# A change to a kernel

A Trainium2 kernel in raw Bass. Each change is traced through the code before it is run; then its result is given, and at the end why.

## The inputs

From the reference program:

~~~python
kernel_name = 'mk_rec_standalone_d1_rec_r8_4cb43b'
~~~

The reference program's inputs, by name, type and shape:

~~~text
r_inputs: float32 [2048, 51, 128]
L0_rec_gru_W: float32 [128, 384]
L0_rec_gru_U: float32 [128, 384]
L0_rec_gru_b: float32 [2, 384]
L0_rec_att_W1: float32 [512, 128]
L0_rec_att_b1: float32 [128]
L0_rec_att_W2: float32 [128, 64]
L0_rec_att_b2: float32 [64]
L0_rec_att_W3: float32 [64, 1]
L0_rec_att_b3: float32 [1]
L0_rec_au_Wu: float32 [128, 128]
L0_rec_au_bu: float32 [128]
L0_rec_au_Uu: float32 [128, 128]
L0_rec_au_Wr: float32 [128, 128]
L0_rec_au_br: float32 [128]
L0_rec_au_Ur: float32 [128, 128]
L0_rec_au_Wc: float32 [128, 128]
L0_rec_au_bc: float32 [128]
L0_rec_au_Uc: float32 [128, 128]
L0_rec_bn_gamma: float32 [256]
L0_rec_bn_beta: float32 [256]
L0_rec_bn_mean: float32 [256]
L0_rec_bn_var: float32 [256]
L0_rec_d_W1: float32 [256, 256]
L0_rec_d_b1: float32 [256]
L0_rec_d_W2: float32 [256, 128]
L0_rec_d_b2: float32 [128]
L0_rec_f_W: float32 [128, 1]
L0_rec_f_b: float32 [1]
~~~

## The kernel

This version passes the check below. Parts that the changes do not touch are left out, as marked.

~~~python
from contextlib import ExitStack
import concourse.bass as bass
from concourse import mybir
ALU = mybir.AluOpType
ACT = mybir.ActivationFunctionType
F32 = mybir.dt.float32
F16 = mybir.dt.float16
I32 = mybir.dt.int32
P = 128
H = P // 2
CH = 512
NC = 4
LEAKY = 0.0003
BN_EPS = 0.001
RSQRT_MAGIC = float(0x5F3759DF)
NEWTON = 4
B_XH, B_A1, B_HH, B_R, B_A2, B_GHH, B_Z, B_GXH = range(8)
B_SCORE, B_GR, B_GU = B_R, B_R, B_Z
B_PAIR = (B_XH, B_A2)
B_R0, B_Z0, B_XH0 = (B_R, B_A2), (B_Z, B_GHH), (B_XH, B_HH)
B_NEWS = (B_GXH, B_A1, B_XH, B_A2)
B_HC = B_GHH
B_D1 = ((B_HH, B_A1), (B_R, B_A2), (B_Z, B_GHH), (B_HH, B_A1))
B_D2, B_F = (B_XH, B_GXH), (B_R, B_A2)
W_Z, W_R, W_H, U_Z, U_R, U_H, A_HS, A_HN, A_2, GW_U, GW_R, GW_C, GU_U, GU_R, GU_C = range(15)
NW = 15
def columns(widths):
    at, out = 0, {}
    for name, n in widths:
        out[name] = slice(at, at + n)
        at += n
    return out, at
PACK_GRU, N_GRU = columns([("W", 3 * P), ("b", 6)])
PACK_STATE, N_STATE = columns([("U", 3 * P)])
PACK_ATT, N_ATT = columns([("W1b", P), ("W1c", P), ("W1a_W1d", 2 * P), ("W2", H), ("w3_row", H), ("w3", 1),
                           ("b1", 1), ("b2", 1), ("b3", 1)])
PACK_REST, N_REST = columns([("gated", 6 * P), ("b_gated", 3), ("gamma", 2), ("beta", 2), ("mean", 2), ("var", 2),
                             ("D1", 4 * P), ("D2", 2 * P), ("F", 1), ("b_d1", 2), ("b_d2", 1), ("b_f", 1)])
def rec_kernel(nc, xs, pack_gru, pack_state, pack_att, pack_rest, out):
    T = xs.shape[0] - 1
    NB = xs.shape[2]
    assert NB == NC * CH and xs.shape[1] == P
    ITEMS = NC * T
    LAG = 10
    HIST = 3 * NC
    LOOP_LO = 4 * NC
    LOOP_HI = ITEMS - NC
    LAST = ITEMS + LAG + 1
    TILED = 5
    SCORED = TILED + NC
    FIRST_SCORED = SCORED - 1
    EARLY = LAG + NC
    LOW_DVE = 2
    WARM = 10
    SPLIT_X, SPLIT_G = LAG - 2, LAG + 2
    assert (LOOP_HI - LOOP_LO) % HIST == 0
    def has(item):
        return 0 <= item < ITEMS
    def pairs_of(low):
        return low % NC == TILED % NC and has(low - TILED)
    def score_of(low):
        return low in (FIRST_SCORED, LAST_SCORED) or (low % NC == SCORED % NC and NC <= low - SCORED < ITEMS - NC)
    def paired(n):
        return n - (TILED - NC)
    def scored(n):
        if isinstance(n, int) and n in (FIRST_SCORED, LAST_SCORED):
            return NC if n == FIRST_SCORED else ITEMS
        return n - (SCORED - NC)
    def att_bank(item):
        return B_GXH if isinstance(item, int) and item < 2 * NC and item % 2 == 0 else B_A1
    LAST_SCORED = ITEMS - NC + SCORED - 2
    with ExitStack() as ctx:
        def sb(name, shape, dt=F32):
            return ctx.enter_context(nc.sbuf_tensor(name, shape, dt))
        def sem(name):
            return ctx.enter_context(nc.semaphore(name))
        p_gru = sb("p_gru", [P, N_GRU])
        p_state = sb("p_state", [P, N_STATE])
        p_att = sb("p_att", [P, N_ATT])
        p_rest = sb("p_rest", [P, N_REST])
        w_hi = sb("w_hi", [P, NW, P], F16)
        w_lo = sb("w_lo", [P, NW, P], F16)
        w2_scaled = sb("w2_scaled", [P, H])
        w1_news = sb("w1_news", [P, P])
        w3_abs = sb("w3_abs", [P, H])
        w3_col = sb("w3_col", [P, 4])
        w3_pair = sb("w3_pair", [P, H], F16)
        b_att2 = sb("b_att2", [P, 1])
# ... lines 89 to 118 left out
        score_rows = nc.dram_tensor("score_rows", (NC, CH), F32, kind="Internal").ap()
# ... lines 120 to 129 left out
        ps = ctx.enter_context(nc.psum_tensor("ps", [P, 8, CH], F32))
# ... lines 131 to 140 left out
        prep = sem("prep")
        b_ready = sem("b_ready")
        gru_half, gru_split = sem("gru_half"), sem("gru_split")
        state_half, state_split = sem("state_half"), sem("state_split")
        att_half, att_split = sem("att_half"), sem("att_split")
        w2_half, w2_split = sem("w2_half"), sem("w2_split")
        gated_half, gated_split = sem("gated_half"), sem("gated_split")
        bn_ready = sem("bn_ready")
        news_pe, c_ready = sem("news_pe"), sem("c_ready")
        xhi_ready, xlo_ready = sem("xhi_ready"), sem("xlo_ready")
        r_pe, hh_pe, z_pe, xh_pe = sem("r_pe"), sem("hh_pe"), sem("z_pe"), sem("xh_pe")
        r_ready, z_ready, hc_ready = sem("r_ready"), sem("z_ready"), sem("hc_ready")
# ... lines 153 to 157 left out
        a1_pe, a1p_ready, a1hi_ready, a1lo_ready = sem("a1_pe"), sem("a1p_ready"), sem("a1hi_ready"), sem("a1lo_ready")
        a2_pe, a2p_ready = [sem(f"a2_pe{p}") for p in range(2)], [sem(f"a2p_ready{p}") for p in range(2)]
        a2hi_ready, a2lo_ready = [sem(f"a2hi_ready{p}") for p in range(2)], [sem(f"a2lo_ready{p}") for p in range(2)]
        score_pe, s_ready = sem("score_pe"), sem("s_ready")
        rows_stored, score_landed = sem("rows_stored"), sem("score_landed")
        gr_pe, ghh_pe, gxh_pe, gu_pe = sem("gr_pe"), sem("ghh_pe"), sem("gxh_pe"), sem("gu_pe")
        gr_ready, gu_ready, gc_ready = sem("gr_ready"), sem("gu_ready"), sem("gc_ready")
        gt1_ready, gt2_ready, gus_ready = sem("gt1_ready"), sem("gt2_ready"), sem("gus_ready")
        gd_ready, ge_ready, g_ready = sem("gd_ready"), sem("ge_ready"), sem("g_ready")
# ... lines 167 to 174 left out
            def load_x(step, c):
                return sp.dma_start(x32[:, c, :], xs[step, :, c * CH:(c + 1) * CH])
            def load_news(c):
                sp.dma_start(news[:, c, :], xs[T, :, c * CH:(c + 1) * CH]).then_inc(news_landed[c], 16)
# ... lines 179 to 186 left out
            def load_step(step, c):
                sp.wait_ge(xlo_ready, 4 * step + (c - 3))
                load_x(step, c).then_inc(x_landed[c], 16)
            def spread_scores(scored, used, stored):
                sp.wait_ge(s_ready, scored)
                if used is not None:
                    sp.wait_ge(gus_ready, used)
                sp.dma_start(score_rows[:, :], s_rows[0:P:P // NC, :]).then_inc(rows_stored, 16)
                sp.wait_ge(rows_stored, stored)
                sp.dma_start(score[:, :, :], score_rows.partition_broadcast(P)).then_inc(score_landed, 16)
# ... lines 197 to 225 left out
            def state_news(item, count):
                c, k = item % NC, item % 2
                if isinstance(item, int) and item < NC:
                    pool.wait_ge(news_landed[c], 16)
                pool.wait_ge(h_ready, count)
                g.tensor_tensor(hn[:, k, :], h32[:, c, :], news[:, c, :], ALU.mult).then_inc(hn_ready, 1)
            def state_news_low(item, count):
                k = item % 2
                pool.wait_ge(hnhi_ready, count)
                g.tensor_tensor(hn_lo[:, k, :], hn[:, k, :], hn_hi[:, k, :], ALU.subtract).then_inc(hnlo_ready, 1)
            def state_low(item, count):
                c = item % NC
                pool.wait_ge(hhi_ready, count)
                g.tensor_tensor(h_lo[:, item % HIST, :], h32[:, c, :], h_hi[:, item % HIST, :], ALU.subtract).then_inc(hlo_ready, 1)
            def input_low(item, count):
                c = item % NC
                pool.wait_ge(xhi_ready, count)
                g.tensor_tensor(x_lo[:, c, :], x32[:, c, :], x_hi[:, c, :], ALU.subtract).then_inc(xlo_ready, 1)
            def split_state():
                hi = w_hi[:, U_Z:U_Z + 3, :].rearrange("p k m -> p (k m)")
                lo = w_lo[:, U_Z:U_Z + 3, :].rearrange("p k m -> p (k m)")
                pool.wait_ge(state_landed, 16)
                g.tensor_copy(hi, p_state[:, :]).then_inc(state_half, 1)
                pool.wait_ge(state_half, 1)
                g.tensor_tensor(lo, p_state[:, :], hi, ALU.subtract).then_inc(state_split, 1)
            def early(low):
                if low + 2 >= NC + 2:
                    if low == NC:
                        pool.wait_ge(xlo_ready, NC + 2)
                    input_low(low + 2, low + 3)
                if has(low - LAG - 1):
                    gated_share(low - LAG - 1, low - LAG, NC)
                if has(low - 1):
                    state_news(low - 1, low)
                    state_low(low - 1, low)
                    state_news_low(low - 1, low)
            def gated_share(item, count, step_count):
                pool.wait_ge(gu_ready, count)
                pool.wait_ge(score_landed, 4 * step_count)
                g.tensor_tensor(gus[:, item % 2, :], gu[:, item % 2, :], score[:, item % NC, :], ALU.mult).then_inc(gus_ready, 1)
# ... lines 266 to 271 left out
                def at(lag):
                    return s0 + (off - lag + 1)
                def landed(lag):
                    return 4 * (s0 + (off - lag - (low - lag) % NC)) + 16
# ... lines 276 to 305 left out
        def _(act):
# ... lines 307 to 310 left out
            def reset_first(c):
                act.wait_ge(r_pe, c + 1)
                a.activation(r[:, c % 2, :], ps[:, B_R0[c % 2], :], ACT.Sigmoid, bias=b_zr[:, 1:2]).then_inc(r_ready, 1)
            def candidate_first(c):
                act.wait_ge(t2_ready, c + 1)
                a.activation(hc[:, c % 2, :], t[:, c % 2, :], ACT.Tanh, bias=b_h).then_inc(hc_ready, 1)
            def update_first(c):
                act.wait_ge(z_pe, c + 1)
                a.activation(ps[:, B_Z0[c % 2], :], ps[:, B_Z0[c % 2], :], ACT.Sigmoid, bias=b_keep[:, 0:1],
                             scale=-1.0).then_inc(z_ready, 1)
            def state_high(item, count):
                act.wait_ge(h_ready, count)
                a.activation(h_hi[:, item % HIST, :], h32[:, item % NC, :], ACT.Copy).then_inc(hhi_ready, 1)
            def state_news_high(item, count):
                act.wait_ge(hn_ready, count)
                a.activation(hn_hi[:, item % 2, :], hn[:, item % 2, :], ACT.Copy).then_inc(hnhi_ready, 1)
            def relu_1_high(item, count):
                act.wait_ge(a1p_ready, count)
                a.activation(a1_hi[:, item % NC, :], ps[:, att_bank(item), :], ACT.Relu).then_inc(a1hi_ready, 1)
            def news_part(c):
                act.wait_ge(news_pe, c + 1)
                a.activation(c_news[:, c, :], ps[:, B_NEWS[c], :], ACT.Identity,
                             bias=p_att[:, PACK_ATT["b1"]]).then_inc(c_ready, 1)
            def input_high(item, landed, freed):
                c = item % NC
                act.wait_ge(x_landed[c], landed)
                if freed is not None:
                    act.wait_ge(z_pe, freed)
                a.activation(x_hi[:, c, :], x32[:, c, :], ACT.Copy).then_inc(xhi_ready, 1)
            def first_high(c):
                input_high(c, 16, None)
            def second_high(c):
                input_high(NC + c, 32, c + 1)
            def split_gated_high(k):
                act.wait_ge(rest_landed, 16)
                hi = w_hi[:, GW_U + 3 * k:GW_U + 3 * k + 3, :].rearrange("p k m -> p (k m)")
                a.activation(hi, p_rest[:, PACK_REST["gated"]][:, 3 * k * P:(3 * k + 3) * P], ACT.Copy).then_inc(gated_half, 1)
            first_high(0)
            first_high(1)
# ... lines 350 to 358 left out
            candidate_first(1)
            state_high(0, 1)
            update_first(2)
            reset_first(3)
            candidate_first(2)
            second_high(0)
            state_news_high(0, 1)
            state_high(1, 2)
            update_first(3)
            candidate_first(3)
            act.wait_ge(att_landed, 16)
            news_part(0)
            state_high(2, 3)
            state_news_high(1, 2)
            news_part(1)
            second_high(1)
            relu_1_high(0, 1)
            news_part(2)
            act.wait_ge(a1_pe, 1)
            state_news_high(2, 3)
            second_high(2)
            def relu_2(p, count):
                act.wait_ge(a2_pe[p], count)
                a.activation(ps[:, B_PAIR[p], :], ps[:, B_PAIR[p], :], ACT.Relu, bias=b_att2[:, 0:1]).then_inc(a2p_ready[p], NC)
            def high_2(p, count):
                act.wait_ge(a2p_ready[p], count)
                a.activation(a2_hi[:, p, :], ps[:, B_PAIR[p], :], ACT.Copy).then_inc(a2hi_ready[p], NC)
            def score_rows_of(count, stored):
                act.wait_ge(score_pe, count)
                if stored is not None:
                    act.wait_ge(rows_stored, stored)
                a.activation(s_rows[:, :], ps[:, B_SCORE, :], ACT.Sigmoid,
                             bias=p_att[:, PACK_ATT["b3"]]).then_inc(s_ready, NC)
            def early(low):
                if score_of(low - 1):
                    score_rows_of(scored(low - 1), None)
                if pairs_of(low - 1):
                    relu_2(0, paired(low - 1))
                    high_2(0, paired(low - 1))
                if has(low - LAG - 1):
                    act.wait_ge(gxh_pe, low - LAG)
                    a.activation(ps[:, B_GXH, :], ps[:, B_GXH, :], ACT.Tanh, bias=b_gated[:, 2:3]).then_inc(gc_ready, 1)
                act.wait_ge(r_pe, low + 1)
                a.activation(r[:, low % 2, :], ps[:, B_R, :], ACT.Sigmoid, bias=b_zr[:, 1:2]).then_inc(r_ready, 1)
                state_high(low - 1, low)
                if pairs_of(low - 1):
                    relu_2(1, paired(low - 1))
                    high_2(1, paired(low - 1))
                if has(low - LAG):
                    act.wait_ge(gu_pe, low - LAG + 1)
                    a.activation(gu[:, (low - LAG) % 2, :], ps[:, B_GU, :], ACT.Sigmoid, bias=b_gated[:, 0:1]).then_inc(gu_ready, 1)
                if low == NC:
                    news_part(3)
                    act.wait_ge(a1_pe, 2)
                    state_news_high(3, 4)
                    relu_1_high(1, 2)
                else:
                    state_news_high(low - 1, low)
                    relu_1_high(low - 2, low - 1)
                act.wait_ge(t2_ready, low + 1)
                a.activation(ps[:, B_HC, :], t[:, low % 2, :], ACT.Tanh, bias=b_h).then_inc(hc_ready, 1)
                act.wait_ge(z_pe, low + 1)
                a.activation(ps[:, B_Z, :], ps[:, B_Z, :], ACT.Sigmoid, bias=b_zr[:, 0:1]).then_inc(z_ready, 1)
                if low == NC:
                    relu_1_high(2, 3)
                if has(low - LAG - 3):
                    act.wait_ge(g_ready, low - LAG - 2)
                    a.activation(g_hi[:, (low - LAG - 3) % NC, :], g32[:, (low - LAG - 3) % NC, :], ACT.Copy).then_inc(ghi_ready, 1)
                input_high(low + 3, 16 * ((low + 3) // NC + 1), low)
                if low == SPLIT_X:
                    split_gated_high(0)
                if low == SPLIT_G:
                    split_gated_high(1)
            def slot(s0, off):
                low = off + (s0 if isinstance(s0, int) else LOOP_LO)
                def at(lag):
                    return s0 + (off - lag + 1)
                def late(lag):
                    return s0 + (off - lag + 1 - NC)
# ... lines 438 to 442 left out
                if has(low - LAG - 1):
                    if low - LAG - 1 < NC:
                        act.wait_ge(gxh_pe, at(LAG + 1))
                        a.activation(ps[:, B_GXH, :], ps[:, B_GXH, :], ACT.Tanh, bias=b_gated[:, 2:3]).then_inc(gc_ready, 1)
                    else:
                        act.wait_ge(gt2_ready, late(LAG + 1))
# ... lines 449 to 491 left out
            def head_1(c):
                for k in range(2):
                    act.wait_ge(d1_pe, 2 * c + k + 1)
                    a.activation(y1p[:, c % 2, k, :], ps[:, B_D1[c][k], :], ACT.Identity,
                                 bias=b_d1[:, k:k + 1]).then_inc(y1p_ready, 1)
            def head_2(c):
                act.wait_ge(d2_pe, c + 1)
                a.activation(y2p[:, c % 2, :], ps[:, B_D2[c % 2], :], ACT.Identity, bias=b_d2).then_inc(y2p_ready, 1)
            def head_out(c):
                act.wait_ge(f_pe, c + 1)
                a.activation(y[0:1, c, :], ps[0:1, B_F[c % 2], :], ACT.Sigmoid, bias=b_f).then_inc(y_ready, 1)
            for c in range(NC + 3):
                if c < NC:
# ... lines 505 to 510 left out
        def _(dve):
            v = nc.vector
            def split(lo, src, half, ready):
                n = src.shape[1] // P
                hi_part = w_hi[:, lo:lo + n, :].rearrange("p k m -> p (k m)")
                lo_part = w_lo[:, lo:lo + n, :].rearrange("p k m -> p (k m)")
                v.tensor_copy(hi_part, src).then_inc(half, 1)
                dve.wait_ge(half, 1)
                v.tensor_tensor(lo_part, src, hi_part, ALU.subtract).then_inc(ready, 1)
            def split_gated_low(k):
                hi = w_hi[:, GW_U + 3 * k:GW_U + 3 * k + 3, :].rearrange("p k m -> p (k m)")
                lo = w_lo[:, GW_U + 3 * k:GW_U + 3 * k + 3, :].rearrange("p k m -> p (k m)")
                dve.wait_ge(gated_half, k + 1)
                v.tensor_tensor(lo, p_rest[:, PACK_REST["gated"]][:, 3 * k * P:(3 * k + 3) * P], hi, ALU.subtract).then_inc(gated_split, 1)
            w1_state = p_att[:, PACK_ATT["W1a_W1d"]]
            def prepare_att_1():
                w1a, w1b, w1c = w1_state[:, 0:P], p_att[:, PACK_ATT["W1b"]], p_att[:, PACK_ATT["W1c"]]
                dve.wait_ge(att_landed, 16)
                v.tensor_tensor(w1_news[:, :], w1b, w1c, ALU.add).then_inc(prep, 1)
                v.tensor_tensor(w1a, w1a, w1b, ALU.subtract).then_inc(prep, 1)
            def split_att_1_high():
                dve.wait_ge(prep, 2)
                v.tensor_copy(w_hi[:, A_HS:A_HS + 2, :].rearrange("p k m -> p (k m)"), w1_state).then_inc(att_half, 1)
            def split_att_1_low():
                hi, lo = (w[:, A_HS:A_HS + 2, :].rearrange("p k m -> p (k m)") for w in (w_hi, w_lo))
                dve.wait_ge(att_half, 1)
                v.tensor_tensor(lo, w1_state, hi, ALU.subtract).then_inc(att_split, 1)
            def prepare_att_2():
                w3, w3_row = p_att[:, PACK_ATT["w3"]], p_att[:, PACK_ATT["w3_row"]]
                v.scalar_tensor_tensor(out=w3_abs[:, :], in0=w3_row, scalar=-1.0, in1=w3_row,
                                       op0=ALU.mult, op1=ALU.max).then_inc(prep, 1)
                v.tensor_scalar(w3_col[:, 0:1], w3, 0.0, None, ALU.is_gt).then_inc(prep, 1)
                v.tensor_scalar(w3_col[:, 1:2], w3, 0.0, None, ALU.is_lt).then_inc(prep, 1)
                v.scalar_tensor_tensor(out=w3_col[:, 3:4], in0=w3, scalar=-1.0, in1=w3,
                                       op0=ALU.mult, op1=ALU.max).then_inc(prep, 1)
                v.memset(w3_pair[:, :], 0.0).then_inc(prep, 1)
                dve.wait_ge(prep, 7)
                v.tensor_tensor(w2_scaled[:, :], p_att[:, PACK_ATT["W2"]], w3_abs[:, :], ALU.mult).then_inc(prep, 1)
                v.tensor_tensor(w3_col[:, 2:3], w3_col[:, 0:1], w3_col[:, 1:2], ALU.subtract).then_inc(prep, 1)
                v.tensor_tensor(b_att2[:, :], p_att[:, PACK_ATT["b2"]], w3_col[:, 3:4], ALU.mult).then_inc(prep, 1)
                dve.wait_ge(prep, 10)
                v.tensor_scalar(w3_pair[0:H, 0:H // 2], ones[0:H, 0:H // 2], w3_col[0:H, 2:3], None, ALU.mult).then_inc(prep, 1)
                v.tensor_scalar(w3_pair[H:P, H // 2:H], ones[H:P, 0:H // 2], w3_col[H:P, 2:3], None, ALU.mult).then_inc(prep, 1)
                v.tensor_copy(w_hi[:, A_2, 0:H], w2_scaled[:, :]).then_inc(w2_half, 1)
                dve.wait_ge(w2_half, 1)
                v.tensor_tensor(w_lo[:, A_2, 0:H], w2_scaled[:, :], w_hi[:, A_2, 0:H], ALU.subtract).then_inc(w2_split, 1)
            def low_2(p, count):
                dve.wait_ge(a2hi_ready[p], count)
                v.tensor_tensor(a2_lo[:, p, :], ps[:, B_PAIR[p], :], a2_hi[:, p, :], ALU.subtract).then_inc(a2lo_ready[p], NC)
            def attention_1_news(item, count):
                dve.wait_ge(a1_pe, count)
                v.tensor_tensor(ps[:, att_bank(item), :], c_news[:, item % NC, :], ps[:, att_bank(item), :], ALU.add).then_inc(a1p_ready, 1)
            def attention_1_low(item, count):
                k = item % NC
                dve.wait_ge(a1hi_ready, count)
                v.scalar_tensor_tensor(out=a1_lo[:, k, :], in0=ps[:, att_bank(item), :], scalar=0.0,
                                       in1=a1_hi[:, k, :], op0=ALU.max, op1=ALU.subtract).then_inc(a1lo_ready, 1)
            def gated_difference(item, count):
                dve.wait_ge(gc_ready, count)
                v.tensor_tensor(ps[:, B_GXH, :], ps[:, B_GXH, :], g32[:, item % NC, :], ALU.subtract).then_inc(gd_ready, 1)
            def gated_step(item, count):
                dve.wait_ge(gd_ready, count)
                dve.wait_ge(gus_ready, count)
                v.tensor_tensor(ps[:, B_GXH, :], ps[:, B_GXH, :], gus[:, item % 2, :], ALU.mult).then_inc(ge_ready, 1)
            def gated_state(item, count):
                dve.wait_ge(ge_ready, count)
                v.tensor_tensor(g32[:, item % NC, :], g32[:, item % NC, :], ps[:, B_GXH, :], ALU.add).then_inc(g_ready, 1)
            var, scale, shift, u, root = bn_t[:, 0, :], bn_t[:, 4, :], bn_t[:, 5, :], bn_t[:, 1, :], bn_t[:, 2, :]
            def bn_guess():
                v.tensor_scalar(var, p_rest[:, PACK_REST["var"]], BN_EPS, None, ALU.add).then_inc(bn_ready, 1)
                dve.wait_ge(bn_ready, 1)
                v.tensor_scalar(u.bitcast(I32), var.bitcast(I32), 1, None, ALU.logical_shift_right).then_inc(bn_ready, 1)
                dve.wait_ge(bn_ready, 2)
                v.tensor_scalar(root.bitcast(I32), u.bitcast(I32), -1, RSQRT_MAGIC, ALU.mult, ALU.add).then_inc(bn_ready, 1)
            def bn_newton(i):
                dve.wait_ge(bn_ready, 4 * i + 3)
                v.tensor_tensor(u, root, root, ALU.mult).then_inc(bn_ready, 1)
                dve.wait_ge(bn_ready, 4 * i + 4)
                v.tensor_tensor(u, u, var, ALU.mult).then_inc(bn_ready, 1)
                dve.wait_ge(bn_ready, 4 * i + 5)
                v.tensor_scalar(u, u, -0.5, 1.5, ALU.mult, ALU.add).then_inc(bn_ready, 1)
                dve.wait_ge(bn_ready, 4 * i + 6)
                v.tensor_tensor(root, root, u, ALU.mult).then_inc(bn_ready, 1)
            def bn_fold():
                dve.wait_ge(bn_ready, 4 * NEWTON + 3)
                v.tensor_tensor(scale, root, p_rest[:, PACK_REST["gamma"]], ALU.mult).then_inc(bn_ready, 1)
                dve.wait_ge(bn_ready, 4 * NEWTON + 4)
                v.tensor_tensor(u, p_rest[:, PACK_REST["mean"]], scale, ALU.mult).then_inc(bn_ready, 1)
                dve.wait_ge(bn_ready, 4 * NEWTON + 5)
                v.tensor_tensor(shift, p_rest[:, PACK_REST["beta"]], u, ALU.subtract).then_inc(bn_ready, 1)
            def bn_news():
                dve.wait_ge(bn_ready, 4 * NEWTON + 6)
                v.tensor_scalar(news_bn[:, :, :], news[:, :, :], scale[:, 1:2], shift[:, 1:2],
                                ALU.mult, ALU.add).then_inc(bn_ready, 1)
            def early(low):
                k = low % 2
                if pairs_of(low - 1):
                    low_2(0, paired(low - 1))
                dve.wait_ge(hh_pe, low - NC + 1)
                dve.wait_ge(r_ready, low + 1)
                v.scalar_tensor_tensor(out=t[:, k, :], in0=ps[:, B_HH, :], scalar=b_hs,
                                       in1=r[:, k, :], op0=ALU.add, op1=ALU.mult).then_inc(t1_ready, NC + 1 if low == NC else 1)
                if has(low - LAG - 1):
                    gated_difference(low - LAG - 1, low - LAG)
                dve.wait_ge(c_ready, min(low - 1, NC))
                item = low - 2 if low > NC else 1
                attention_1_news(item, item + 1)
                if pairs_of(low - 1):
                    low_2(1, paired(low - 1))
                dve.wait_ge(t1_ready, low + 1)
                dve.wait_ge(xh_pe, low + 1)
                v.tensor_tensor(t[:, k, :], t[:, k, :], ps[:, B_XH, :], ALU.add).then_inc(t2_ready, 1)
                if has(low - LAG - 1):
                    gated_step(low - LAG - 1, low - LAG)
                attention_1_low(item, item + 1)
                if has(low - LAG - 1):
                    gated_state(low - LAG - 1, low - LAG)
                dve.wait_ge(hc_ready, low + 1)
                v.tensor_tensor(d[:, k, :], h32[:, low % NC, :], ps[:, B_HC, :], ALU.subtract).then_inc(d_early, 1)
                dve.wait_ge(d_early, low - NC + 1)
                dve.wait_ge(z_ready, low + 1)
                v.tensor_tensor(d[:, k, :], d[:, k, :], ps[:, B_Z, :], ALU.mult).then_inc(e_ready, NC + 1 if low == NC else 1)
                dve.wait_ge(e_ready, low + 1)
                v.tensor_tensor(h32[:, low % NC, :], d[:, k, :], ps[:, B_HC, :], ALU.add).then_inc(h_ready, 1)
                if low == NC:
                    dve.wait_ge(c_ready, 3)
                    attention_1_news(2, 3)
                    attention_1_low(2, 3)
                if low == SPLIT_X:
                    split_gated_low(0)
                if low == SPLIT_G:
                    split_gated_low(1)
            def slot(s0, off):
                low = off + (s0 if isinstance(s0, int) else LOOP_LO)
                def at(lag):
                    return s0 + (off - lag + 1)
                def late(lag):
                    return s0 + (off - lag + 1 - NC)
# ... lines 649 to 695 left out
            def input_low(item):
                c = item % NC
                dve.wait_ge(xhi_ready, item + 1)
                dve.wait_ge(xlo_ready, item)
                v.tensor_tensor(x_lo[:, c, :], x32[:, c, :], x_hi[:, c, :], ALU.subtract).then_inc(xlo_ready, 1)
            for c in range(LOW_DVE):
                input_low(c)
            dve.wait_ge(zeroed, 2)
            def candidate_first(c):
                dve.wait_ge(r_ready, c + 1)
                dve.wait_ge(xh_pe, c + 1)
                v.scalar_tensor_tensor(out=t[:, c % 2, :], in0=r[:, c % 2, :], scalar=b_hs, in1=ps[:, B_XH0[c % 2], :],
                                       op0=ALU.mult, op1=ALU.add).then_inc(t2_ready, 1)
            def new_state_first(c):
                dve.wait_ge(hc_ready, c + 1)
                dve.wait_ge(z_ready, c + 1)
                v.tensor_tensor(h32[:, c, :], hc[:, c % 2, :], ps[:, B_Z0[c % 2], :], ALU.mult).then_inc(h_ready, 1)
            candidate_first(0)
            candidate_first(1)
            new_state_first(0)
            prepare_att_1()
            candidate_first(2)
            new_state_first(1)
            split_att_1_high()
            candidate_first(3)
            new_state_first(2)
            split_att_1_low()
            new_state_first(3)
            input_low(NC)
            input_low(NC + 1)
            dve.wait_ge(c_ready, 1)
            attention_1_news(0, 1)
            attention_1_low(0, 1)
            prepare_att_2()
            for s in range(NC, EARLY):
                early(s)
            for s in range(EARLY, LOOP_LO):
# ... lines 733 to 757 left out
            def head_1(c):
                for k in range(2):
                    dve.wait_ge(y1p_ready, 2 * c + k + 1)
                    if c >= 2:
                        dve.wait_ge(d2_pe, c - 1)
                    v.scalar_tensor_tensor(out=y1[:, c % 2, k, :], in0=y1p[:, c % 2, k, :], scalar=LEAKY,
                                           in1=y1p[:, c % 2, k, :], op0=ALU.mult, op1=ALU.max).then_inc(y1_ready, 1)
            def head_2(c):
                dve.wait_ge(y2p_ready, c + 1)
                v.scalar_tensor_tensor(out=y2[:, c % 2, :], in0=y2p[:, c % 2, :], scalar=LEAKY,
                                       in1=y2p[:, c % 2, :], op0=ALU.mult, op1=ALU.max).then_inc(y2_ready, 1)
# ... lines 769 to 774 left out
        def _(pe):
            m = nc.tensor
            def split_product(bank, w, hi, lo, start, stop):
                m.matmul(ps[:, bank, :], w_hi[:, w, :], hi, start=start, stop=False)
                m.matmul(ps[:, bank, :], w_hi[:, w, :], lo, start=False, stop=False)
                return m.matmul(ps[:, bank, :], w_lo[:, w, :], hi, start=False, stop=stop)
            def news_part(c):
                pe.wait_ge(news_landed[c], 16)
                if c == 0:
                    pe.wait_ge(prep, 1)
                if c >= 2:
                    pe.wait_ge(t2_ready, 3)
                    pe.wait_ge(r_ready, 4)
                m.matmul(ps[:, B_NEWS[c], :], w1_news[:, :], news[:, c, :], start=True, stop=True).then_inc(news_pe, 1)
            def attention_1(item, count):
                c, k, bank = item % HIST, item % 2, att_bank(item)
                pe.wait_ge(hlo_ready, count)
                split_product(bank, A_HS, h_hi[:, c, :], h_lo[:, c, :], start=True, stop=False)
                pe.wait_ge(hnlo_ready, count)
                split_product(bank, A_HN, hn_hi[:, k, :], hn_lo[:, k, :], start=False, stop=True).then_inc(a1_pe, 1)
            def candidate_state(item, count):
                pe.wait_ge(hlo_ready, count)
                return split_product(B_HH, U_H, h_hi[:, item % HIST, :], h_lo[:, item % HIST, :], start=True, stop=True).then_inc(hh_pe, 1)
# ... lines 798 to 827 left out
            candidate_state(0, 1)
            def scores(count):
                for p in range(2):
                    pe.wait_ge(a2lo_ready[p], count)
                for part in (a2_hi, a2_lo):
                    for p in range(2):
                        done = m.matmul(ps[p * H:(p + 1) * H, B_SCORE, :], w3_pair[:, :], part[:, p, :],
                                        start=part is a2_hi, stop=part is a2_lo)
                done.then_inc(score_pe, NC)
            def attention_2(p):
                done = None
                for w, a1 in ((w_hi, a1_hi), (w_lo, a1_hi), (w_hi, a1_lo)):
                    for k in range(2):
                        done = m.matmul(ps[k * H:(k + 1) * H, B_PAIR[p], :], w[:, A_2, 0:H], a1[:, 2 * p + k, :],
                                        start=w is w_hi and a1 is a1_hi, stop=a1 is a1_lo)
                done.then_inc(a2_pe[p], NC)
            def early(low):
                x = (x_hi[:, low % NC, :], x_lo[:, low % NC, :])
                h = (h_hi[:, (low - NC) % HIST, :], h_lo[:, (low - NC) % HIST, :])
                hg = (h_hi[:, (low - LAG) % HIST, :], h_lo[:, (low - LAG) % HIST, :])
                pe.wait_ge(r_ready, low)
                if score_of(low - 1):
                    pe.wait_ge(s_ready, scored(low - 1))
                pe.wait_ge(xlo_ready, low + 1)
                split_product(B_R, W_R, *x, start=True, stop=False)
                pe.wait_ge(hlo_ready, low - NC + 1)
                split_product(B_R, U_R, *h, start=False, stop=True).then_inc(r_pe, 1)
                if low == NC:
                    pe.wait_ge(c_ready, 2)
                    attention_1(1, 2)
                else:
                    item = low - 2
                    pe.wait_ge(a1lo_ready, item - 1 if item < 2 * NC else item)
                    attention_1(item, item + 1)
                if has(low - LAG):
                    if low == LAG:
                        pe.wait_ge(gated_split, 1)
                    pe.wait_ge(e_ready, low)
                    split_product(B_GU, GW_U, *hg, start=True, stop=True).then_inc(gu_pe, 1)
                if low == NC:
                    pe.wait_ge(c_ready, 3)
                if pairs_of(low - 1):
                    pe.wait_ge(a2lo_ready[0], paired(low - 1))
                pe.wait_ge(t2_ready, low)
                split_product(B_XH, W_H, *x, start=True, stop=True).then_inc(xh_pe, 1)
                if has(low - LAG):
                    if low == LAG:
                        pe.wait_ge(a1lo_ready, 2 * NC - 1)
                    else:
                        pe.wait_ge(g_ready, low - LAG)
                    split_product(B_GXH, GW_C, *hg, start=True, stop=True).then_inc(gxh_pe, 1)
                    pe.wait_ge(gu_ready, low - LAG + 1)
                elif low == NC:
                    pe.wait_ge(h_ready, NC)
                else:
                    pe.wait_ge(e_ready, low)
                split_product(B_Z, W_Z, *x, start=True, stop=False)
                split_product(B_Z, U_Z, *h, start=False, stop=True).then_inc(z_pe, 1)
                if low == NC:
                    pe.wait_ge(a1lo_ready, 1)
                    attention_1(2, 3)
                pe.wait_ge(t1_ready, low + 1)
                candidate_state(low - NC + 1, low - NC + 2)
                if score_of(low):
                    scores(scored(low))
                if pairs_of(low):
                    pe.wait_ge(a1lo_ready, low - 1)
                    pe.wait_ge(t2_ready, low + 1)
                    attention_2(0)
                    if low == TILED:
                        pe.wait_ge(c_ready, NC)
                        pe.wait_ge(w2_split, 1)
                    else:
                        pe.wait_ge(a2lo_ready[1], paired(low - NC))
                    attention_2(1)
            def slot(s0, off):
                low = off + (s0 if isinstance(s0, int) else LOOP_LO)
                def at(lag):
                    return s0 + (off - lag + 1)
                def late(lag):
                    return s0 + (off - lag + 1 - NC)
                def parts(hi, lo, n, lag):
                    k = (low - lag) % n
                    return hi[:, k, :], lo[:, k, :]
# ... lines 912 to 915 left out
                if has(low - 2):
                    pe.wait_ge(a1lo_ready, at(3))
                    attention_1(low - 2, at(2))
                if gru:
# ... lines 920 to 1008 left out
            def head_1_state(c):
                pe.wait_ge(gbn_ready, c + 1)
                for k in range(2):
                    m.matmul(ps[:, B_D1[c][k], :], dw1[:, 0, k * P:(k + 1) * P], g_bn[:, c, :],
                             start=False, stop=True).then_inc(d1_pe, 1)
            def head_2(c):
                if c == 0:
                    pe.wait_ge(a2lo_ready[0], ITEMS)
                elif c == 1:
                    pe.wait_ge(g_ready, ITEMS)
                else:
                    pe.wait_ge(y2p_ready, c - 1)
                bank = B_D2[c % 2]
                pe.wait_ge(y1_ready, 2 * c + 2)
                m.matmul(ps[:, bank, :], dw2[:, 0, :], y1[:, c % 2, 0, :], start=True, stop=False)
                m.matmul(ps[:, bank, :], dw2[:, 1, :], y1[:, c % 2, 1, :], start=False, stop=True).then_inc(d2_pe, 1)
            def head_out(c):
                if c < 2:
                    pe.wait_ge(y1p_ready, 4)
                else:
                    pe.wait_ge(y_ready, c - 1)
                pe.wait_ge(y2_ready, c + 1)
                m.matmul(ps[0:1, B_F[c % 2], :], p_rest[:, PACK_REST["F"]], y2[:, c % 2, :],
                         start=True, stop=True).then_inc(f_pe, 1)
# ... lines 1033 to 1044 left out
def kernel(**inputs):
# ... lines 1046 to 1050 left out
    def column(v):
        return v.reshape(-1, P).T
    def row(v):
        return np.broadcast_to(v.reshape(1, -1), (P, v.size))
    def twice(v):
        return np.concatenate([v.reshape(H, 1)] * 2)
    def pack(parts, n):
        out = np.ascontiguousarray(np.concatenate(parts, axis=1))
        assert out.shape == (P, n)
        return out
    w1 = w["att_W1"]
    arrays = {
        "xs": np.ascontiguousarray(x.transpose(1, 2, 0)),
        "pack_gru": pack([w["gru_W"], column(w["gru_b"])], N_GRU),
        "pack_state": pack([w["gru_U"]], N_STATE),
        "pack_att": pack([w1[P:2 * P], w1[2 * P:3 * P], w1[0:P], w1[3 * P:4 * P], w["att_W2"], row(w["att_W3"]),
                          twice(w["att_W3"]), column(w["att_b1"]), twice(w["att_b2"]), row(w["att_b3"])], N_ATT),
        "pack_rest": pack([w["au_Wu"], w["au_Wr"], w["au_Wc"], w["au_Uu"], w["au_Ur"], w["au_Uc"],
                           column(w["au_bu"]), column(w["au_br"]), column(w["au_bc"]),
# ... lines 1070 to 1075 left out
    for name, value in arrays.items():
        feed[f"in_{name}"] = value
        args.append(nc.dram_tensor(f"in_{name}", value.shape, mybir.dt.from_np(value.dtype), kind="ExternalInput").ap())
    out = nc.dram_tensor("out_y", (1, x.shape[0]), F32, kind="ExternalOutput").ap()
# ... lines 1080 to 1083 left out
~~~

## The check

Each version is built for the chip and then run in the instruction-level simulator with its race detector on. The run must end, and the outputs must be finite and agree with the reference within bounds. A version can fail by a data race, a semaphore race, a deadlock, NaN or inf, wrong values, a read of memory that it has not written, or a refusal by the build. The simulator fills memory that was never written with NaN and refuses most reads of bytes that still belong to an earlier tile. The race detector takes semaphore waits and drains, with what follows from them, as order. Queue order serves between TensorE's matmuls and transposes, except in the row-tile case below; on another engine it does not order a compute instruction's write after an earlier compute instruction's read, whatever the distance. It also counts as data races, when nothing orders them, two engines on one PSUM bank and 32-partition quadrant, reads included; two matmuls from different row tiles of one tiling mode into one bank and quadrant; and two Pool instructions in which different Q7 cores both read or both write the same 16 partitions, the cores being counted from each operand's start partition. A wait on an engine's compute instruction covers its earlier compute instructions. Most reads of SBUF or PSUM bytes last written under another tensor's name are refused, padding included.

## Change 1, to the kernel above

~~~diff
--- before.py
+++ after.py
@@ -32,7 +32,7 @@
     return out, at
 PACK_GRU, N_GRU = columns([("W", 3 * P), ("b", 6)])
 PACK_STATE, N_STATE = columns([("U", 3 * P)])
-PACK_ATT, N_ATT = columns([("W1b", P), ("W1c", P), ("W1a_W1d", 2 * P), ("W2", H), ("w3_row", H), ("w3", 1),
+PACK_ATT, N_ATT = columns([("W1b", P), ("W1c", P), ("W1a_W1d_W2", 2 * P + H), ("w3", 1),
                            ("b1", 1), ("b2", 1), ("b3", 1)])
 PACK_REST, N_REST = columns([("gated", 6 * P), ("b_gated", 3), ("gamma", 2), ("beta", 2), ("mean", 2), ("var", 2),
                              ("D1", 4 * P), ("D2", 2 * P), ("F", 1), ("b_d1", 2), ("b_d2", 1), ("b_f", 1)])
@@ -52,7 +52,7 @@
     EARLY = LAG + NC
     LOW_DVE = 2
     WARM = 10
-    SPLIT_X, SPLIT_G = LAG - 2, LAG + 2
+    SPLIT_X, SPLIT_G = LAG - 3, LAG + 1
     assert (LOOP_HI - LOOP_LO) % HIST == 0
     def has(item):
         return 0 <= item < ITEMS
@@ -80,9 +80,7 @@
         p_rest = sb("p_rest", [P, N_REST])
         w_hi = sb("w_hi", [P, NW, P], F16)
         w_lo = sb("w_lo", [P, NW, P], F16)
-        w2_scaled = sb("w2_scaled", [P, H])
         w1_news = sb("w1_news", [P, P])
-        w3_abs = sb("w3_abs", [P, H])
         w3_col = sb("w3_col", [P, 4])
         w3_pair = sb("w3_pair", [P, H], F16)
         b_att2 = sb("b_att2", [P, 1])
@@ -143,7 +141,6 @@
         gru_half, gru_split = sem("gru_half"), sem("gru_split")
         state_half, state_split = sem("state_half"), sem("state_split")
         att_half, att_split = sem("att_half"), sem("att_split")
-        w2_half, w2_split = sem("w2_half"), sem("w2_split")
         gated_half, gated_split = sem("gated_half"), sem("gated_split")
         bn_ready = sem("bn_ready")
         news_pe, c_ready = sem("news_pe"), sem("c_ready")
@@ -359,27 +356,28 @@
             candidate_first(1)
             state_high(0, 1)
             update_first(2)
+            state_news_high(0, 1)
             reset_first(3)
             candidate_first(2)
-            second_high(0)
-            state_news_high(0, 1)
             state_high(1, 2)
             update_first(3)
+            second_high(0)
             candidate_first(3)
             act.wait_ge(att_landed, 16)
-            news_part(0)
             state_high(2, 3)
             state_news_high(1, 2)
+            news_part(0)
             news_part(1)
             second_high(1)
+            news_part(2)
             relu_1_high(0, 1)
-            news_part(2)
             act.wait_ge(a1_pe, 1)
             state_news_high(2, 3)
             second_high(2)
             def relu_2(p, count):
                 act.wait_ge(a2_pe[p], count)
-                a.activation(ps[:, B_PAIR[p], :], ps[:, B_PAIR[p], :], ACT.Relu, bias=b_att2[:, 0:1]).then_inc(a2p_ready[p], NC)
+                a.activation(ps[:, B_PAIR[p], :], ps[:, B_PAIR[p], :], ACT.Relu, bias=b_att2[:, 0:1],
+                             scale=w3_col[:, 3:4]).then_inc(a2p_ready[p], NC)
             def high_2(p, count):
                 act.wait_ge(a2p_ready[p], count)
                 a.activation(a2_hi[:, p, :], ps[:, B_PAIR[p], :], ACT.Copy).then_inc(a2hi_ready[p], NC)
@@ -390,9 +388,9 @@
                 a.activation(s_rows[:, :], ps[:, B_SCORE, :], ACT.Sigmoid,
                              bias=p_att[:, PACK_ATT["b3"]]).then_inc(s_ready, NC)
             def early(low):
-                if score_of(low - 1):
-                    score_rows_of(scored(low - 1), None)
                 if pairs_of(low - 1):
+                    if low - 1 == TILED:
+                        act.wait_ge(prep, 8)
                     relu_2(0, paired(low - 1))
                     high_2(0, paired(low - 1))
                 if has(low - LAG - 1):
@@ -409,17 +407,19 @@
                     a.activation(gu[:, (low - LAG) % 2, :], ps[:, B_GU, :], ACT.Sigmoid, bias=b_gated[:, 0:1]).then_inc(gu_ready, 1)
                 if low == NC:
                     news_part(3)
-                    act.wait_ge(a1_pe, 2)
-                    state_news_high(3, 4)
                     relu_1_high(1, 2)
                 else:
                     state_news_high(low - 1, low)
+                    if low == FIRST_SCORED:
+                        score_rows_of(NC, None)
                     relu_1_high(low - 2, low - 1)
                 act.wait_ge(t2_ready, low + 1)
                 a.activation(ps[:, B_HC, :], t[:, low % 2, :], ACT.Tanh, bias=b_h).then_inc(hc_ready, 1)
                 act.wait_ge(z_pe, low + 1)
                 a.activation(ps[:, B_Z, :], ps[:, B_Z, :], ACT.Sigmoid, bias=b_zr[:, 0:1]).then_inc(z_ready, 1)
                 if low == NC:
+                    act.wait_ge(a1_pe, 2)
+                    state_news_high(3, 4)
                     relu_1_high(2, 3)
                 if has(low - LAG - 3):
                     act.wait_ge(g_ready, low - LAG - 2)
@@ -522,38 +522,34 @@
                 lo = w_lo[:, GW_U + 3 * k:GW_U + 3 * k + 3, :].rearrange("p k m -> p (k m)")
                 dve.wait_ge(gated_half, k + 1)
                 v.tensor_tensor(lo, p_rest[:, PACK_REST["gated"]][:, 3 * k * P:(3 * k + 3) * P], hi, ALU.subtract).then_inc(gated_split, 1)
-            w1_state = p_att[:, PACK_ATT["W1a_W1d"]]
+            att_cols = 2 * P + H
+            att_w = p_att[:, PACK_ATT["W1a_W1d_W2"]]
+            att_hi = w_hi[:, A_HS:A_HS + 3, :].rearrange("p k m -> p (k m)")[:, 0:att_cols]
+            att_lo = w_lo[:, A_HS:A_HS + 3, :].rearrange("p k m -> p (k m)")[:, 0:att_cols]
             def prepare_att_1():
-                w1a, w1b, w1c = w1_state[:, 0:P], p_att[:, PACK_ATT["W1b"]], p_att[:, PACK_ATT["W1c"]]
+                w1a, w1b, w1c = att_w[:, 0:P], p_att[:, PACK_ATT["W1b"]], p_att[:, PACK_ATT["W1c"]]
                 dve.wait_ge(att_landed, 16)
                 v.tensor_tensor(w1_news[:, :], w1b, w1c, ALU.add).then_inc(prep, 1)
                 v.tensor_tensor(w1a, w1a, w1b, ALU.subtract).then_inc(prep, 1)
-            def split_att_1_high():
+            def split_att_high():
                 dve.wait_ge(prep, 2)
-                v.tensor_copy(w_hi[:, A_HS:A_HS + 2, :].rearrange("p k m -> p (k m)"), w1_state).then_inc(att_half, 1)
-            def split_att_1_low():
-                hi, lo = (w[:, A_HS:A_HS + 2, :].rearrange("p k m -> p (k m)") for w in (w_hi, w_lo))
+                v.tensor_copy(att_hi, att_w).then_inc(att_half, 1)
+            def split_att_low():
                 dve.wait_ge(att_half, 1)
-                v.tensor_tensor(lo, w1_state, hi, ALU.subtract).then_inc(att_split, 1)
+                v.tensor_tensor(att_lo, att_w, att_hi, ALU.subtract).then_inc(att_split, 1)
             def prepare_att_2():
-                w3, w3_row = p_att[:, PACK_ATT["w3"]], p_att[:, PACK_ATT["w3_row"]]
-                v.scalar_tensor_tensor(out=w3_abs[:, :], in0=w3_row, scalar=-1.0, in1=w3_row,
-                                       op0=ALU.mult, op1=ALU.max).then_inc(prep, 1)
+                w3 = p_att[:, PACK_ATT["w3"]]
                 v.tensor_scalar(w3_col[:, 0:1], w3, 0.0, None, ALU.is_gt).then_inc(prep, 1)
                 v.tensor_scalar(w3_col[:, 1:2], w3, 0.0, None, ALU.is_lt).then_inc(prep, 1)
                 v.scalar_tensor_tensor(out=w3_col[:, 3:4], in0=w3, scalar=-1.0, in1=w3,
                                        op0=ALU.mult, op1=ALU.max).then_inc(prep, 1)
                 v.memset(w3_pair[:, :], 0.0).then_inc(prep, 1)
-                dve.wait_ge(prep, 7)
-                v.tensor_tensor(w2_scaled[:, :], p_att[:, PACK_ATT["W2"]], w3_abs[:, :], ALU.mult).then_inc(prep, 1)
+                dve.wait_ge(prep, 6)
                 v.tensor_tensor(w3_col[:, 2:3], w3_col[:, 0:1], w3_col[:, 1:2], ALU.subtract).then_inc(prep, 1)
                 v.tensor_tensor(b_att2[:, :], p_att[:, PACK_ATT["b2"]], w3_col[:, 3:4], ALU.mult).then_inc(prep, 1)
-                dve.wait_ge(prep, 10)
+                dve.wait_ge(prep, 8)
                 v.tensor_scalar(w3_pair[0:H, 0:H // 2], ones[0:H, 0:H // 2], w3_col[0:H, 2:3], None, ALU.mult).then_inc(prep, 1)
                 v.tensor_scalar(w3_pair[H:P, H // 2:H], ones[H:P, 0:H // 2], w3_col[H:P, 2:3], None, ALU.mult).then_inc(prep, 1)
-                v.tensor_copy(w_hi[:, A_2, 0:H], w2_scaled[:, :]).then_inc(w2_half, 1)
-                dve.wait_ge(w2_half, 1)
-                v.tensor_tensor(w_lo[:, A_2, 0:H], w2_scaled[:, :], w_hi[:, A_2, 0:H], ALU.subtract).then_inc(w2_split, 1)
             def low_2(p, count):
                 dve.wait_ge(a2hi_ready[p], count)
                 v.tensor_tensor(a2_lo[:, p, :], ps[:, B_PAIR[p], :], a2_hi[:, p, :], ALU.subtract).then_inc(a2lo_ready[p], NC)
@@ -612,6 +608,8 @@
                                        in1=r[:, k, :], op0=ALU.add, op1=ALU.mult).then_inc(t1_ready, NC + 1 if low == NC else 1)
                 if has(low - LAG - 1):
                     gated_difference(low - LAG - 1, low - LAG)
+                    gated_step(low - LAG - 1, low - LAG)
+                    gated_state(low - LAG - 1, low - LAG)
                 dve.wait_ge(c_ready, min(low - 1, NC))
                 item = low - 2 if low > NC else 1
                 attention_1_news(item, item + 1)
@@ -620,11 +618,7 @@
                 dve.wait_ge(t1_ready, low + 1)
                 dve.wait_ge(xh_pe, low + 1)
                 v.tensor_tensor(t[:, k, :], t[:, k, :], ps[:, B_XH, :], ALU.add).then_inc(t2_ready, 1)
-                if has(low - LAG - 1):
-                    gated_step(low - LAG - 1, low - LAG)
                 attention_1_low(item, item + 1)
-                if has(low - LAG - 1):
-                    gated_state(low - LAG - 1, low - LAG)
                 dve.wait_ge(hc_ready, low + 1)
                 v.tensor_tensor(d[:, k, :], h32[:, low % NC, :], ps[:, B_HC, :], ALU.subtract).then_inc(d_early, 1)
                 dve.wait_ge(d_early, low - NC + 1)
@@ -716,17 +710,17 @@
             prepare_att_1()
             candidate_first(2)
             new_state_first(1)
-            split_att_1_high()
+            split_att_high()
             candidate_first(3)
             new_state_first(2)
-            split_att_1_low()
+            split_att_low()
             new_state_first(3)
             input_low(NC)
+            prepare_att_2()
             input_low(NC + 1)
             dve.wait_ge(c_ready, 1)
             attention_1_news(0, 1)
             attention_1_low(0, 1)
-            prepare_att_2()
             for s in range(NC, EARLY):
                 early(s)
             for s in range(EARLY, LOOP_LO):
@@ -846,8 +840,8 @@
                 h = (h_hi[:, (low - NC) % HIST, :], h_lo[:, (low - NC) % HIST, :])
                 hg = (h_hi[:, (low - LAG) % HIST, :], h_lo[:, (low - LAG) % HIST, :])
                 pe.wait_ge(r_ready, low)
-                if score_of(low - 1):
-                    pe.wait_ge(s_ready, scored(low - 1))
+                if low == FIRST_SCORED + 1:
+                    pe.wait_ge(s_ready, NC)
                 pe.wait_ge(xlo_ready, low + 1)
                 split_product(B_R, W_R, *x, start=True, stop=False)
                 pe.wait_ge(hlo_ready, low - NC + 1)
@@ -859,6 +853,9 @@
                     item = low - 2
                     pe.wait_ge(a1lo_ready, item - 1 if item < 2 * NC else item)
                     attention_1(item, item + 1)
+                if low == FIRST_SCORED:
+                    pe.wait_ge(r_ready, low + 1)
+                    scores(NC)
                 if has(low - LAG):
                     if low == LAG:
                         pe.wait_ge(gated_split, 1)
@@ -871,11 +868,6 @@
                 pe.wait_ge(t2_ready, low)
                 split_product(B_XH, W_H, *x, start=True, stop=True).then_inc(xh_pe, 1)
                 if has(low - LAG):
-                    if low == LAG:
-                        pe.wait_ge(a1lo_ready, 2 * NC - 1)
-                    else:
-                        pe.wait_ge(g_ready, low - LAG)
-                    split_product(B_GXH, GW_C, *hg, start=True, stop=True).then_inc(gxh_pe, 1)
                     pe.wait_ge(gu_ready, low - LAG + 1)
                 elif low == NC:
                     pe.wait_ge(h_ready, NC)
@@ -888,7 +880,14 @@
                     attention_1(2, 3)
                 pe.wait_ge(t1_ready, low + 1)
                 candidate_state(low - NC + 1, low - NC + 2)
-                if score_of(low):
+                if has(low - LAG):
+                    if low == LAG:
+                        pe.wait_ge(a1lo_ready, 2 * NC - 1)
+                    else:
+                        pe.wait_ge(g_ready, low - LAG)
+                    split_product(B_GXH, GW_C, *hg, start=True, stop=True).then_inc(gxh_pe, 1)
+                if low > FIRST_SCORED and score_of(low):
+                    pe.wait_ge(r_ready, low + 1)
                     scores(scored(low))
                 if pairs_of(low):
                     pe.wait_ge(a1lo_ready, low - 1)
@@ -896,7 +895,6 @@
                     attention_2(0)
                     if low == TILED:
                         pe.wait_ge(c_ready, NC)
-                        pe.wait_ge(w2_split, 1)
                     else:
                         pe.wait_ge(a2lo_ready[1], paired(low - NC))
                     attention_2(1)
@@ -1063,7 +1061,7 @@
         "xs": np.ascontiguousarray(x.transpose(1, 2, 0)),
         "pack_gru": pack([w["gru_W"], column(w["gru_b"])], N_GRU),
         "pack_state": pack([w["gru_U"]], N_STATE),
-        "pack_att": pack([w1[P:2 * P], w1[2 * P:3 * P], w1[0:P], w1[3 * P:4 * P], w["att_W2"], row(w["att_W3"]),
+        "pack_att": pack([w1[P:2 * P], w1[2 * P:3 * P], w1[0:P], w1[3 * P:4 * P], w["att_W2"],
                           twice(w["att_W3"]), column(w["att_b1"]), twice(w["att_b2"]), row(w["att_b3"])], N_ATT),
         "pack_rest": pack([w["au_Wu"], w["au_Wr"], w["au_Wc"], w["au_Uu"], w["au_Ur"], w["au_Uc"],
                            column(w["au_bu"]), column(w["au_br"]), column(w["au_bc"]),
~~~

### Trace

1. Hunks in order.
 - `PACK_ATT`: W1a, W1d and W2 become one 320-column field, and `w3_row` goes.
 - `SPLIT_X, SPLIT_G` become 7 and 11.
 - Buffers `w2_scaled` and `w3_abs`, and semaphores `w2_half` and `w2_split`, are removed.
 - ACT start-up: `state_news_high(0,1)` earlier, `second_high(0)` later, `news_part(0)` later, `news_part(2)` before `relu_1_high(0,1)`.
 - `relu_2`: adds `scale=w3_col[:, 3:4]`; a wait `prep >= 8` is added.
 - ACT `early`: score read moves into low 8; `state_news_high(3,4)` moves after the Z sigmoid.
 - DVE: one split covers three weight slots; `prep` is recounted; gated ops move up; `prepare_att_2` moves up.
 - PE: first `scores` moves up in low 8; the GXH product moves after `candidate_state`; the `w2_split` wait goes.
 - Host pack drops the W3 row.

2. Layout of the attention pack. Widths are 128+128+320+1+1+1+1 = 580. The host concatenates 128+128+128+128+64 and four single columns, also 580. Inside the field, W1a is at 0, W1d at 128 and W2 at 256. `A_HS, A_HN, A_2` are 6, 7, 8, so `w_hi[:, A_HS:A_HS + 3, :]` flattened and cut to 320 columns gives slots 6 and 7 whole and 64 columns of slot 8. PE reads `w[:, A_2, 0:H]`, exactly those 64. The layout agrees.

3. Arithmetic. Formerly W2's columns and b2 were both multiplied by |w3|. Now ACT gives relu(|w3|·x + b2·|w3|), which is what the Trainium skill's ScalarE page computes as func(scale·in + bias). `twice(w["att_W3"])` places w3[p mod 64] on partition p, matching the two 64-row outputs of `attention_2`. A [128,1] pointer scale is legal on that engine. The value is the same up to rounding.

4. Are the scale and bias written before ACT reads them? `prep` runs 1, 2 in `prepare_att_1`; then is_gt 3, is_lt 4, abs 5, memset 6; sign 7, `b_att2` 8; the two halves of `w3_pair` 9 and 10. The DVE waits of 6 and 8 cover their operands. ACT at low 6 executes `act.wait_ge(prep, 8)`, which covers columns 3 and `b_att2`. All increments come from one engine in order, so no other increment can meet that wait.

5. What ordered `w3_pair` and the A_2 weights for PE? `attention_2` at low 5 follows `pe.wait_ge(a1lo_ready, low - 1)`, a DVE instruction later than `split_att_low`, so losing `w2_split` opens nothing. `scores` waits `a2lo_ready[p]`, later on DVE than `prep` 10. Both are covered.

6. `prepare_att_2` reads `ones` sooner than before. Its writer is in the left-out lines. DVE has already passed `dve.wait_ge(zeroed, 2)`, and `input_low(NC)` waits `xlo_ready` 4, of which DVE supplies only two; the others come from elsewhere, after earlier work there. The printed lines show no exposure.

7. ACT start-up buffers. `candidate_first(2)` reuses `hc` slot 0 after `state_high(0,1)` (h_ready 1); `candidate_first(3)` reuses slot 1 after `state_high(1,2)` (h_ready 2). `reset_first(3)` reuses `r` slot 1 after `candidate_first(1)` (t2_ready 2). `state_news_high(2,3)` still follows `act.wait_ge(a1_pe, 1)`. All reuse waits survive.

8. Could the start-up order deadlock? `state_news_high(0,1)` needs Pool's `hn` 0, which needs h_ready 1 and a DMA; `state_high(0,1)` already passed h_ready 1. `news_part(0)` now follows h_ready 3 and hn_ready 2; DVE reaches `new_state_first(2)` without any `c_ready`. `second_high(0)` precedes `candidate_first(3)` on ACT; DVE's `input_low(NC)` only follows `new_state_first(3)`. `news_part(2)` needs news_pe 3, whose PE waits are t2_ready 3 and r_ready 4, both met. The PE and Pool start-up bodies are left out; nothing printed makes them wait for `relu_1_high(0,1)` before news 2.

9. Low 4. ACT runs `news_part(3)`, `relu_1_high(1,2)`, tanh, Z sigmoid, then `a1_pe` 2 and `state_news_high(3,4)`, then `relu_1_high(2,3)`. Does PE need hnlo 4 before z_pe 5? Its low 4 uses `attention_1(1,2)` and later `attention_1(2,3)`, needing counts 2 and 3; item 3 comes at low 5. DVE `attention_1_news(1,2)` needs c_ready 3, already given. Reuse: `hn_hi` slot 1 is rewritten after `a1_pe` 2; slot 0 at low 5 after a1p_ready 3. No cycle and no race appear.

10. First score. FIRST_SCORED = 8, and `early` covers 4 to 13, so `score_of` holds there only at 8 and 13. Old ACT acted at low 9 alone, so replacing it with low 8 loses no trip. PE low 8 waits r_ready 9, then writes B_R. ACT at low 8 has already issued that r sigmoid, needing only r_pe 9, then hn_ready 8 and score_pe 4. PE's a2lo counts of 4 come from DVE low 6. PE low 9 waits s_ready 4 before rewriting B_R. At low 13 `scored` is 8, a2lo is 8 from DVE low 10, and r_ready 14 is explicit. The order closes.

11. The GXH product now follows `candidate_state` in PE's `early`. At low 10 the bank's last other user is attention item 6, closed by `a1lo_ready` 7. At low 11 it waits g_ready 1, from DVE low 11; that needs gc_ready 1 (ACT low 11, from PE low 10) and gus_ready 1 (Pool low 11, from gu_ready 1 and score_landed 16). At low 13 it waits g_ready 3, from DVE low 13, whose gc_ready 3 comes from PE low 12. ACT at slot 14 waits gxh_pe 4, given by PE low 13. No wait points forward.

12. Did waits tied to the moved product protect others? `gu` slot 0 is rewritten at ACT low 12 after Pool's share 0: gu_pe 3 follows PE's g_ready 1 at the end of low 11, which implies gus_ready 1. `gus` slot 0 is rewritten by share 2 at low 13 after gu_ready 3, behind the same g_ready 1, which follows step 0. Z still waits gu_ready. `h_hi` for item low-10 is rewritten only by item low+2, whose h_ready follows a later PE product. All hold.

13. DVE gated chain earlier: difference, step and state keep gd, gus and ge waits. Before the chain is t1, so r_ready and hh_pe come first; ACT issues gc before r in that slot, so no crossing.

14. Splits. SPLIT_X 7: ACT issues high 0 at the end of low 7 and DVE waits `gated_half` 1 at its end; PE wants gated_split 1 at low 10. SPLIT_G 11 precedes the first state-weight use, which is in the left-out slot. `rest_landed` is a DMA whose issue place on SP is left out.

15. Weighing. The riskiest new access is the moved GXH product together with the `gu` and `gus` reuse, closed by `pe.wait_ge(g_ready, low - LAG)` before the next GU product. The new scale read is closed by `prep` 8. What remains is the unprinted start-up order on PE, Pool and SP. The forecast is a pass.

Verdict before the run: it passes the check (chance of passing: 88 in 100).

### Result

The version passed the check.

## Why change 1 passed

A near version deadlocked:

~~~text
DeadlockException: Deadlock detected!
simulate(): machine quiescent with 7 timeline(s) still parked — deadlock:
  Core 0: ACT waits for PE, PE waits for ACT.
  The program has branches, so an instruction said to be still to come may never run.
  Core 0: ACT is stuck at I-953 (EventSemaphore, just before kernel.py:388): score_pe (Sem159) is 4 and must be >= 8. PE I-3512 (Matmult, kernel.py:828) would add 4, but comes 185 instructions after I-3267, where PE is stuck; 5 more instructions would add to it.
[cut]
~~~

From that version to this one:

~~~diff
--- before.py
+++ after.py
@@ -887,4 +887,7 @@
                         pe.wait_ge(g_ready, low - LAG)
                     split_product(B_GXH, GW_C, *hg, start=True, stop=True).then_inc(gxh_pe, 1)
+                if low > FIRST_SCORED and score_of(low):
+                    pe.wait_ge(r_ready, low + 1)
+                    scores(scored(low))
                 if pairs_of(low):
                     pe.wait_ge(a1lo_ready, low - 1)
~~~

Change 1 splits the score calls in `early`, which runs low 4 to 13. `score_of` holds there at 8 and 13. `if low == FIRST_SCORED:` serves 8, so `if low > FIRST_SCORED and score_of(low):` must serve 13, with `scored(13)` = 13 - 5 = 8. `done.then_inc(score_pe, NC)` adds 4 per call, so the second call lifts `score_pe` from 4 to 8.

The near version lacks exactly that second call. Its message fits: ACT is parked with `score_pe` at 4 and needing 8, and PE I-3512, which would add 4, comes 185 instructions after I-3267, where PE waits for ACT. The parked wait is likely the `act.wait_ge(score_pe, count)` of a score read in `slot` at low 14; that call is left out.

In the passing version the call is issued on PE before `slot` begins. Its own waits look backward: `a2lo_ready` 8 comes from DVE low 10, and `r_ready` 14 from ACT low 13, which needs `r_pe` 14, already issued. `r_ready` 14 also keeps `scores` off bank `B_R` until ACT has read it.

The deciding rule, that a wait is met only if the issued increments reach its value, comes from the code and the message.

The trace in hindsight. Step 10 decided it: it counted `score_of` at 8 and 13, gave `scored` 8, `a2lo_ready` 8 and `r_ready` 14, and these recount correctly. It closed the consumer side only for low 8 and 9; the read of the second score lies in the left-out part of `slot`, which the near version's message supports.

Step 8 leaves out `news_landed` among the waits of news part 2, without effect. Steps 6, 8 and 14 rest partly on left-out lines: the writer of `ones`, the start-up bodies of PE and Pool, and the SP load with the `slot` use of the gated weights. The pass settles those doubts for the simulator, not for the chip.

To carry over. When a conditional call that feeds a counting semaphore is split into a special first case and a general case, list every iteration for which the old condition held and check that the new branches together still issue each increment before its waiter.
